# A change to a kernel

A Trainium2 kernel in Tile for eight cores. Each change is traced through the code before it is run; then its result is given, and at the end why.

## The reference

~~~python
import numpy as np
import jax
import jax.numpy as jnp
def _softmax(x, axis=-1):
    return jax.nn.softmax(x, axis=axis)
def _gelu(x):
    return jax.nn.gelu(x, approximate=True)
def _silu(x):
    return jax.nn.silu(x)
def _sigmoid(x):
    return jax.nn.sigmoid(x)
def _layernorm(x, axis=-1, eps=1e-05):
    m = jnp.mean(x, axis=axis, keepdims=True)
    v = jnp.var(x, axis=axis, keepdims=True)
    return (x - m) / jnp.sqrt(v + eps)
def _scatter_add(tgt, idx, src, axis=0):
    return tgt.at[idx].add(src)
def _segment_sum(src, seg, n):
    return jax.ops.segment_sum(src, seg, n)
kernel_name = 'mk_xattn_ffn_d1_seqx_r4_0defcc'
def setup_float32(seed: int=0):
    np.random.seed(seed)
    _w = jnp.asarray
    def _rec_inputs():
        import jax
        import jax.numpy as jnp
        _rk = jax.random.key(0)
        x = 7.22e-05 + 1 * jax.random.normal(jax.random.fold_in(_rk, 1), (64, 128, 256), jnp.float32)
        _lenS = 128 - jax.random.randint(jax.random.fold_in(_rk, 7), (64,), 0, max(1, 128 // 4) + 1, jnp.int32)
        _lenS2 = 128 - jax.random.randint(jax.random.fold_in(_rk, 8), (64,), 0, max(1, 128 // 4) + 1, jnp.int32)
        _ctx_768P = jax.random.normal(jax.random.fold_in(_rk, 11), (64, 16, 192), jnp.float32)
        _ctx_768c = jax.random.dirichlet(jax.random.fold_in(_rk, 511), 0.3 * jnp.ones((16,), jnp.float32), (64, 128))
        _ctx_768t = jnp.einsum('bsk,bkd->bsd', _ctx_768c, _ctx_768P)
        _ctx_768t = _ctx_768t * jax.lax.rsqrt(jnp.mean(jnp.square(_ctx_768t)) + 1e-12) * 0.953939
        ctx_768 = -0.000191848 + 0.999787 * (_ctx_768t + 0.3 * jax.random.normal(jax.random.fold_in(_rk, 611), (64, 128, 192), jnp.float32))
        return (x, ctx_768)
    x, ctx_768 = _rec_inputs()
    def _L0_xattn_setup():
        import jax, jax.numpy as jnp
        import numpy as np
        HEADS = 16
        DIM_HEAD = 64
        QUERY_DIM = 256
        CONTEXT_DIM = 192
        INNER = HEADS * DIM_HEAD
        SCALE = DIM_HEAD ** (-0.5)
        key = jax.random.key(0)
        ks = jax.random.split(key, 7)
        B, Sq, Skv = (4, 512, 512)
        x = jax.random.normal(ks[0], (B, Sq, QUERY_DIM), dtype=jnp.float32)
        context = jax.random.normal(ks[1], (B, Skv, CONTEXT_DIM), dtype=jnp.float32)
        w_q = jax.random.normal(ks[2], (QUERY_DIM, INNER), dtype=jnp.float32) / np.sqrt(QUERY_DIM)
        w_k = jax.random.normal(ks[3], (CONTEXT_DIM, INNER), dtype=jnp.float32) / np.sqrt(CONTEXT_DIM)
        w_v = jax.random.normal(ks[4], (CONTEXT_DIM, INNER), dtype=jnp.float32) / np.sqrt(CONTEXT_DIM)
        w_o = jax.random.normal(ks[5], (INNER, QUERY_DIM), dtype=jnp.float32) / np.sqrt(INNER)
        b_o = jax.random.normal(ks[6], (QUERY_DIM,), dtype=jnp.float32) * 0.02
        return {'x': x, 'context': context, 'w_q': w_q, 'w_k': w_k, 'w_v': w_v, 'w_o': w_o, 'b_o': b_o}
    _L0_xattn_all = _L0_xattn_setup()
    _L0_xattn_in = {k: v for k, v in _L0_xattn_all.items() if k in ('w_q', 'w_k', 'w_v', 'w_o', 'b_o')}
    del _L0_xattn_all
    def _L0_ffn_setup():
        import jax, jax.numpy as jnp
        import numpy as np
        B, T, D, H, E = (4, 512, 256, 512, 8)
        TOP_K = int(E * 0.25)
        key = jax.random.key(0)
        ks = jax.random.split(key, 6)
        x = jax.random.normal(ks[0], (B, T, D), dtype=jnp.float32)
        gate = jax.random.normal(ks[1], (D, E), dtype=jnp.float32)
        W1 = jax.random.normal(ks[2], (E, D, H), dtype=jnp.float32) * D ** (-0.5)
        b1 = jnp.zeros((E, H), dtype=jnp.float32)
        W2 = jax.random.normal(ks[3], (E, H, D), dtype=jnp.float32) * H ** (-0.5)
        b2 = jnp.zeros((E, D), dtype=jnp.float32)
        return {'x': x, 'gate': gate, 'W1': W1, 'b1': b1, 'W2': W2, 'b2': b2}
    _L0_ffn_all = _L0_ffn_setup()
    _L0_ffn_in = {k: v for k, v in _L0_ffn_all.items() if k in ('gate', 'W1', 'b1', 'W2', 'b2')}
    del _L0_ffn_all
    return {'x': x, 'ctx_768': ctx_768, 'L0_xattn_w_q': _L0_xattn_in['w_q'], 'L0_xattn_w_k': _L0_xattn_in['w_k'], 'L0_xattn_w_v': _L0_xattn_in['w_v'], 'L0_xattn_w_o': _L0_xattn_in['w_o'], 'L0_xattn_b_o': _L0_xattn_in['b_o'], 'L0_ffn_gate': _L0_ffn_in['gate'], 'L0_ffn_W1': _L0_ffn_in['W1'], 'L0_ffn_b1': _L0_ffn_in['b1'], 'L0_ffn_W2': _L0_ffn_in['W2'], 'L0_ffn_b2': _L0_ffn_in['b2']}
def reference_float32(x, ctx_768, L0_xattn_w_q, L0_xattn_w_k, L0_xattn_w_v, L0_xattn_w_o, L0_xattn_b_o, L0_ffn_gate, L0_ffn_W1, L0_ffn_b1, L0_ffn_W2, L0_ffn_b2):
    import jax
    import jax.numpy as jnp
    def _L0_xattn_ref(x, context, w_q, w_k, w_v, w_o, b_o):
        import jax, jax.numpy as jnp
        import numpy as np
        HEADS = 16
        DIM_HEAD = 64
        QUERY_DIM = 256
        CONTEXT_DIM = 192
        INNER = HEADS * DIM_HEAD
        SCALE = DIM_HEAD ** (-0.5)
        B, Sq, _ = x.shape
        Skv = context.shape[1]
        q = (x @ w_q).reshape(B, Sq, HEADS, DIM_HEAD).transpose(0, 2, 1, 3)
        k = (context @ w_k).reshape(B, Skv, HEADS, DIM_HEAD).transpose(0, 2, 1, 3)
        v = (context @ w_v).reshape(B, Skv, HEADS, DIM_HEAD).transpose(0, 2, 1, 3)
        sim = jnp.einsum('bhid,bhjd->bhij', q, k) * SCALE
        attn = jax.nn.softmax(sim, axis=-1)
        out = jnp.einsum('bhij,bhjd->bhid', attn, v)
        out = out.transpose(0, 2, 1, 3).reshape(B, Sq, INNER)
        return out @ w_o + b_o
    def _L0_ffn_ref(x, gate, W1, b1, W2, b2):
        import jax, jax.numpy as jnp
        import numpy as np
        B, T, D, H, E = (4, 512, 256, 512, 8)
        TOP_K = int(E * 0.25)
        raw_gate = jax.nn.softmax(jnp.einsum('btd,de->bte', x, gate), axis=-1)
        topk_scores, topk_idx = jax.lax.top_k(raw_gate, TOP_K)
        mask = jax.nn.one_hot(topk_idx, E, dtype=raw_gate.dtype).sum(axis=-2)
        gate_topk = mask * raw_gate
        gate_topk = gate_topk / jnp.maximum(gate_topk.sum(axis=-1, keepdims=True), 1e-12)
        h = jax.nn.relu(jnp.einsum('btd,edh->beth', x, W1) + b1[None, :, None, :])
        expert_out = jnp.einsum('beth,ehd->betd', h, W2) + b2[None, :, None, :]
        out = jnp.einsum('bte,betd->btd', gate_topk, expert_out)
        return out
    x = x + _L0_xattn_ref(_layernorm(x, axis=-1), ctx_768, L0_xattn_w_q, L0_xattn_w_k, L0_xattn_w_v, L0_xattn_w_o, L0_xattn_b_o)
    x = x + _L0_ffn_ref(_layernorm(x, axis=-1), L0_ffn_gate, L0_ffn_W1, L0_ffn_b1, L0_ffn_W2, L0_ffn_b2)
    return x
_drawn_inputs = setup_float32
def setup_float32(seed=0):
    import zlib
    import numpy as np
    out = dict(_drawn_inputs(seed))
    spreads = {'L0_ffn_b1': (0.0, 0.1), 'L0_ffn_b2': (0.0, 0.1)}
    factors = {}
    for name, (base, spread) in spreads.items():
        noise = np.random.default_rng([zlib.crc32(name.encode()), seed]).standard_normal(out[name].shape)
        drawn = base * np.exp(spread * noise) if base else spread * noise
        out[name] = jnp.asarray(drawn.astype(out[name].dtype))
    for name, factor in factors.items():
        out[name] = (out[name] * factor).astype(out[name].dtype)
    return out
def setup_inputs():
    return {k: jnp.asarray(v).astype(jnp.bfloat16) for k, v in setup_float32(0).items()}
def reference(**inputs):
    out = reference_float32(**{k: v.astype(jnp.float32) for k, v in inputs.items()})
    return jax.tree.map(lambda v: v.astype(jnp.bfloat16), out)
~~~

## The kernel

This version passes the check below. Lines that stand in the diff are not repeated here, as marked.

~~~python
from concourse import bass, mybir
from concourse.libnrt import PhysicalAddress, get_dma_mask_from_physical, logical_to_physical_core_id
from concourse.masks import make_identity
BF = mybir.dt.bfloat16
F32 = mybir.dt.float32
I32 = mybir.dt.int32
U32 = mybir.dt.uint32
ACTF = mybir.ActivationFunctionType
OP = mybir.AluOpType
AX = mybir.AxisListType
ET = mybir.EngineType
GROUPS = [list(range(8))]
def input_shard_spec():
    d = ("core_a", "core_b", "hbm")
    return {"x": (d, None, None), "ctx_768": (d, None, None)}
def kernel(tc, ins, outs):
    nc = tc.nc
    x, ctx = ins["x"], ins["ctx_768"]
    wq, wk, wv, wo, bo = (ins["L0_xattn_" + n] for n in ("w_q", "w_k", "w_v", "w_o", "b_o"))
    gate, W1, b1, W2, b2 = (ins["L0_ffn_" + n] for n in ("gate", "W1", "b1", "W2", "b2"))
    out = outs[0]
    with (
        tc.sbuf_pool(name="c", bufs=1) as C,
        tc.sbuf_pool(name="w", bufs=2) as W,
        tc.psum_pool(name="ps", bufs=1) as PS,
    ):
        def wide(shape, dt):
            return PS.tile(shape, dt, tag="wide", bufs=2, name="ps_wide")
        def bank(shape, dt):
            return PS.tile(shape, dt, tag="bank", bufs=4, name="ps_bank")
        flip = [0]
        def evac(o, i):
            flip[0] ^= 1
            if flip[0]:
                nc.vector.tensor_copy(out=o, in_=i)
            else:
                nc.scalar.copy(out=o, in_=i)
        ident = C.tile([128, 128], BF, name="ident")
        nc.vector.memset(ident[:], 0.0)
        nc.gpsimd.affine_select(out=ident[:], in_=ident[:], compare_op=OP.not_equal, fill=1.0, base=0,
# ... lines 41 to 71 stand in the diff
        def layernorm(dst, src, n, eng):
            st_ = W.tile([128, n, 6], F32, name="st%d" % n)
            mv = W.tile([128, n, 2], F32, name="mv%d" % n)
            rs = W.tile([128, n], F32, name="rs%d" % n)
            for i in range(n):
                nc.vector.bn_stats(out=st_[:, i, :], in_=src[:, i, :])
            for i in range(n):
                nc.vector.bn_aggr(out=mv[:, i, :], in_=st_[:, i, :])
            nc.gpsimd.tensor_scalar(out=rs[:], in0=mv[:, :, 1], scalar1=1e-5, scalar2=None, op0=OP.add)
            nc.gpsimd.tensor_tensor(out=rs[:], in0=rs[:], in1=mhalf[:, 0:n], op=OP.pow)
# ... lines 82 to 163 stand in the diff
            atf = at[:].rearrange("p c d -> p (c d)")
# ... lines 165 to 190 stand in the diff
                po = bank([128, 2, 256], F32)
                for i in range(2):
                    b = 4 * s + 2 * j + i
                    for m in range(8):
                        nc.tensor.matmul(po[:, i, :], lhsT=aT[:, m, b * 128:b * 128 + 128], rhs=wos[:, m, :], start=m == 0, stop=False)
                    nc.tensor.matmul(po[:, i, :], lhsT=ones[0:1, :], rhs=bos[:], start=False, stop=True)
                nc.vector.tensor_tensor(out=x2[:, 2 * j:2 * j + 2, :], in0=po[:], in1=xs[:, 4 * s + 2 * j:4 * s + 2 * j + 2, :], op=OP.add)
                yield
            y = M_.tile([128, 4, 256], BF, name="y")
            layernorm(y, x2, 4, nc.vector)
            py = bank([128, 2, 512], BF)
            for i in range(4):
                for k in range(2):
                    nc.tensor.transpose(py[:, k, i * 128:i * 128 + 128], y[:, i, k * 128:k * 128 + 128], ident[:])
            yT = M_.tile([128, 2, 512], BF, name="yT")
            nc.scalar.copy(out=yT[:], in_=py[:])
            yield
            pl = bank([128, 4, 8], F32)
            for i in range(4):
                for k in range(2):
                    nc.tensor.matmul(pl[:, i, :], lhsT=yT[:, k, i * 128:i * 128 + 128], rhs=gts[:, k, :], start=k == 0, stop=k == 1)
            L = M_.tile([128, 4, 8], F32, name="L")
            nc.vector.tensor_copy(out=L[:], in_=pl[:])
            mx = M_.tile([128, 4, 8], F32, name="mx")
            ix = M_.tile([128, 4, 8], U32, name="ix")
            for i in range(4):
                nc.vector.max(out=mx[:, i, :], in_=L[:, i, :])
            for i in range(4):
                nc.vector.max_index(out=ix[:, i, :], in_max=mx[:, i, :], in_values=L[:, i, :])
            ixf = M_.tile([128, 4, 2], F32, name="ixf")
            nc.vector.tensor_copy(out=ixf[:], in_=ix[:, :, 0:2])
            OH = M_.tile([128, 8, 8], F32, name="OH")
            LT = M_.tile([128, 8, 8], F32, name="LT")
            i8 = iota8[:].unsqueeze(1).broadcast_to([128, 8, 8])
            ixb = ixf[:].rearrange("p a (k o) -> p (a k) o", o=1).broadcast_to([128, 8, 8])
            nc.vector.tensor_tensor(out=OH[:], in0=i8, in1=ixb, op=OP.is_equal)
            nc.vector.tensor_tensor(out=LT[:], in0=i8, in1=ixb, op=OP.is_gt)
            MM = M_.tile([128, 4, 16], BF, name="MM")
            nc.vector.tensor_tensor(out=MM[:, :, 0:8], in0=LT[:, 0::2, :], in1=LT[:, 1::2, :], op=OP.add)
            nc.vector.tensor_tensor(out=MM[:, :, 8:16], in0=OH[:, 0::2, :], in1=OH[:, 1::2, :], op=OP.add)
            pp = bank([128, 72], F32)
            for i in range(4):
                o = pp[:, 8 * i:8 * i + 8]
                f = i - i % 2
                nc.tensor.matmul(o, lhsT=ones[:], rhs=MM[:, f, 0:8], start=True, stop=False)
                nc.tensor.matmul(o, lhsT=ones[:], rhs=MM[:, f + 1, 0:8], start=False, stop=False)
                if i % 2:
                    nc.tensor.matmul(o, lhsT=ones[:], rhs=MM[:, f, 8:16], start=False, stop=False)
                nc.tensor.matmul(o, lhsT=upper[:], rhs=MM[:, i, 8:16], start=False, stop=True)
            for j in range(2):
                for i in range(2):
                    nc.tensor.matmul(pp[:, 32 + 16 * j:48 + 16 * j], lhsT=ones[:], rhs=MM[:, 2 * j + i, :], start=i == 0, stop=i == 1)
            for i in range(4):
                nc.tensor.matmul(pp[:, 64:72], lhsT=ones[:], rhs=MM[:, i, 8:16], start=i == 0, stop=i == 3)
            yield
            ci = M_.tile([1, 32], I32, name="ci")
            nc.vector.tensor_scalar(out=ci[:, 0:8], in0=pp[0:1, 64:72], scalar1=1.0, scalar2=None, op0=OP.max)
            nc.vector.tensor_copy(out=ci[:, 8:24].rearrange("p (j e) -> p j e", j=2),
                                  in_=pp[0:1, 32:64].rearrange("p (j e) -> p j e", j=2)[:, :, 0:8])
            nc.vector.tensor_copy(out=ci[:, 24:32], in_=pp[0:1, 40:48])
            sl = M_.tile([128, 8, 8], F32, name="sl")
            nc.vector.tensor_tensor(out=sl[:].rearrange("p (i k) e -> p i k e", k=2),
                                    in0=pp[:, 0:32].rearrange("p (i e) -> p i e", e=8).unsqueeze(2).broadcast_to([128, 4, 2, 8]),
# ... lines 254 to 266 stand in the diff
                        nc.tensor.matmul(px[:], lhsT=y[:, 2 * j + i, k * 128:k * 128 + 128], rhs=S0[:, i, :], start=i == 0, stop=i == 1)
                    nc.scalar.copy(out=xg[2 * s + j][:, k, 0:512], in_=px[:])
                yield
# ... lines 270 to 276 stand in the diff
            nc.vector.tensor_tensor(out=T2[:], in0=E[:, :, 0], in1=E[:, :, 1], op=OP.add)
# ... lines 278 to 301 stand in the diff
            _, v = nc.values_load_multi_w_load_instructions(
                ci[0:1, 8:24], engines=[ET.DVE, ET.Pool], min_val=0, max_val=512, skip_runtime_bounds_check_because=why)
            _, ca = nc.values_load_multi_w_load_instructions(
                ci[0:1, 24:32], engines=[ET.DVE, ET.Pool], min_val=0, max_val=256, skip_runtime_bounds_check_because=why)
            sa, sb = v[0:8], v[8:16]
            regs = {}
            for eng in (nc.tensor, nc.vector, nc.scalar):
                rs = [eng.shape_register(8 * s + e) for e in range(8)]
                regs[eng] = rs
                for q in range(0, 8, 4):
                    eng.move_shape(rs[q:q + 4], [[(1, w[e])] for e in range(q, q + 4)])
# ... lines 313 to 322 stand in the diff
                        m = 2 * m2 + mi
                        for k in range(2):
                            nc.tensor.matmul(ph[:, mi, :].shape_from_register(rp), lhsT=W1s[:, e, k, m * 128:m * 128 + 128],
                                             rhs=xe[:, k, :].shape_from_register(rp), start=k == 0, stop=k == 1)
                        if mi == 0 or m2 == 0:
                            nc.scalar.activation(out=hT[:, m, :].shape_from_register(ra), in_=ph[:, mi, :].shape_from_register(ra),
                                                 func=ACTF.Relu, bias=b1f[:, e, m:m + 1])
                        else:
# ... lines 331 to 337 stand in the diff
                        nc.tensor.matmul(pe_[:].shape_from_register(rp), lhsT=W2s[:, e, k, d * 128:d * 128 + 128],
                                         rhs=hT[:, k, :].shape_from_register(rp), start=k == 0, stop=k == 3)
                    if d:
                        nc.vector.tensor_scalar(out=oe_[:, d, 0:512].shape_from_register(rv), in0=pe_[:].shape_from_register(rv),
                                                scalar1=b2f[:, e, d:d + 1], scalar2=None, op0=OP.add)
# ... lines 343 to 402 stand in the diff
~~~

## The check

Each version is built for the chip and then run in the instruction-level simulator with its race detector on. The run must end, and the outputs must be finite and agree with the reference within bounds. A version can fail by a data race, a semaphore race, a deadlock, NaN or inf, wrong values, a read of memory that it has not written, or a refusal by the build. The simulator fills memory that was never written with NaN and refuses most reads of bytes that still belong to an earlier tile. Tile gives a tile its slot at its first write; tiles of one tag take their slots in the order in which the code first writes them, while other ready work may be reordered; a deadlock over slots is found when the kernel is built.

## Change 1, to the kernel above

~~~diff
--- before.py
+++ after.py
@@ -41,31 +41,45 @@
                                 pattern=[[-1, 128]], channel_multiplier=1)
         mhalf = C.tile([128, 8], F32, name="mhalf")
         nc.vector.memset(mhalf[:], -0.5)
-        A_ = tc.sbuf_pool(name="att", bufs=1)
-        AT = A_.__enter__()
+        wos = C.tile([128, 8, 256], BF, name="wos")
+        bos = C.tile([1, 256], BF, name="bos")
+        gts = C.tile([128, 2, 8], BF, name="gts")
+        b1s = C.tile([32, 128], BF, name="b1s")
+        b2s = C.tile([16, 128], BF, name="b2s")
+        W1s = C.tile([128, 8, 2, 512], BF, name="W1s")
+        W2s = C.tile([128, 8, 4, 256], BF, name="W2s")
         xs = C.tile([128, 8, 256], BF, name="xs")
-        cs = AT.tile([128, 8, 192], BF, name="cs")
-        wqs = AT.tile([128, 2, 1024], BF, name="wqs")
-        wks = AT.tile([96, 2, 1024], BF, name="wks")
-        wvs = AT.tile([96, 2, 1024], BF, name="wvs")
-        for s in range(2):
-            nc.sync.dma_start(out=cs[:, 4 * s:4 * s + 4, :], in_=ctx[4 * s:4 * s + 4].rearrange("b p d -> p b d"))
-            nc.scalar.dma_start(out=xs[:, 4 * s:4 * s + 4, :], in_=x[4 * s:4 * s + 4].rearrange("b p d -> p b d"))
+        every = C.tile([128, 2, 8, 512], BF, name="every")
+        every_d = nc.dram_tensor("every_d", [2, 8, 128, 512], BF)
+        aT = C.tile([128, 8, 1024], BF, name="aT")
+        RI = C.tile([128, 128], F32, name="RI")
+        P1_ = tc.sbuf_pool(name="proj", bufs=1)
+        P1 = P1_.__enter__()
+        QB_ = tc.sbuf_pool(name="qkv1", bufs=1, side="right")
+        QB = QB_.__enter__()
+        QA_ = tc.sbuf_pool(name="qkv0", bufs=1, side="right")
+        QA = QA_.__enter__()
+        qT = [p.tile([128, 8, 512], BF, name="qT") for p in (QA, QB)]
+        kT = [p.tile([128, 8, 512], BF, name="kT") for p in (QA, QB)]
+        va = [p.tile([128, 4, 16, 65], BF, name="va") for p in (QA, QB)]
+        cs = P1.tile([128, 8, 192], BF, name="cs")
+        wqs = P1.tile([128, 2, 1024], BF, name="wqs")
+        wks = P1.tile([96, 2, 1024], BF, name="wks")
+        wvs = P1.tile([96, 2, 1024], BF, name="wvs")
+        def half_load(eng, dst, src, s):
+            eng.dma_start(out=dst[:, 4 * s:4 * s + 4, :], in_=src[4 * s:4 * s + 4].rearrange("b p d -> p b d"))
+        half_load(nc.sync, cs, ctx, 0)
+        half_load(nc.scalar, xs, x, 0)
         nc.sync.dma_start(out=wks[:], in_=wk[:, :].rearrange("(k p) n -> p k n", p=96))
         nc.scalar.dma_start(out=wqs[:], in_=wq[:, :].rearrange("(k p) n -> p k n", p=128))
         nc.sync.dma_start(out=wvs[:], in_=wv[:, :].rearrange("(k p) n -> p k n", p=96))
-        wos = C.tile([128, 8, 256], BF, name="wos")
+        half_load(nc.sync, cs, ctx, 1)
+        half_load(nc.sync, xs, x, 1)
         nc.sync.dma_start(out=wos[:], in_=wo[:, :].rearrange("(m p) n -> p m n", p=128))
-        bos = C.tile([1, 256], BF, name="bos")
         nc.sync.dma_start(out=bos[:], in_=bo[:].unsqueeze(0))
-        gts = C.tile([128, 2, 8], BF, name="gts")
         nc.sync.dma_start(out=gts[:], in_=gate[:, :].rearrange("(k p) e -> p k e", p=128))
-        b1s = C.tile([32, 128], BF, name="b1s")
         nc.sync.dma_start(out=b1s[:], in_=b1[:, :].rearrange("e (m p) -> (e m) p", p=128))
-        b2s = C.tile([16, 128], BF, name="b2s")
         nc.sync.dma_start(out=b2s[:], in_=b2[:, :].rearrange("e (m p) -> (e m) p", p=128))
-        W1s = C.tile([128, 8, 2, 512], BF, name="W1s")
-        W2s = C.tile([128, 8, 4, 256], BF, name="W2s")
         for e in range(0, 8, 2):
             nc.sync.dma_start(out=W1s[:, e:e + 2], in_=W1[e:e + 2].rearrange("e (k p) n -> p e k n", p=128))
             nc.sync.dma_start(out=W2s[:, e:e + 2], in_=W2[e:e + 2].rearrange("e (k p) n -> p e k n", p=128))
@@ -82,82 +96,63 @@
             for i in range(n):
                 eng.tensor_scalar(out=dst[:, i, :], in0=src[:, i, :], scalar1=mv[:, i, 0:1],
                                   scalar2=rs[:, i:i + 1], op0=OP.subtract, op1=OP.mult)
-        xh = AT.tile([128, 8, 256], BF, name="xh")
-        xT = AT.tile([128, 2, 1024], BF, name="xT")
-        cT = AT.tile([96, 2, 1024], BF, name="cT")
-        va = AT.tile([128, 8, 16, 65], BF, name="va")
-        for s in range(2):
+        xT = P1.tile([128, 2, 1024], BF, name="xT")
+        cT = P1.tile([96, 2, 1024], BF, name="cT")
+        def prep_c(s):
             pc = bank([96, 2, 512], BF)
             for t in range(4):
                 for k in range(2):
                     nc.tensor.transpose(pc[:, k, t * 128:t * 128 + 128], cs[:, 4 * s + t, 96 * k:96 * k + 96], ident[:])
             nc.scalar.copy(out=cT[:, :, 512 * s:512 * s + 512], in_=pc[:])
-        for s in range(2):
-            layernorm(xh[:, 4 * s:4 * s + 4, :], xs[:, 4 * s:4 * s + 4, :], 4, nc.vector)
+        def prep_x(s):
+            xh = P1.tile([128, 4, 256], BF, name="xh")
+            layernorm(xh, xs[:, 4 * s:4 * s + 4, :], 4, nc.vector)
             pc = bank([128, 2, 512], BF)
             for t in range(4):
                 for k in range(2):
-                    nc.tensor.transpose(pc[:, k, t * 128:t * 128 + 128], xh[:, 4 * s + t, k * 128:k * 128 + 128], ident[:])
-            evac(xT[:, :, 512 * s:512 * s + 512], pc[:])
-        nc.gpsimd.memset(va[:, :, :, 64:65], 1.0)
-        ones = C.tile([128, 128], BF, name="ones")
-        nc.gpsimd.memset(ones[:], 1.0)
-        upper = C.tile([128, 128], BF, name="upper")
-        nc.gpsimd.affine_select(out=upper[:], in_=ones[:], compare_op=OP.is_gt, fill=0.0, base=0,
-                                pattern=[[1, 128]], channel_multiplier=-1)
-        iota = C.tile([128, 512], mybir.dt.int16, name="iota")
-        nc.gpsimd.iota(iota[:], [[1, 512]], base=0, channel_multiplier=0)
-        iota8 = C.tile([128, 8], F32, name="iota8")
-        nc.gpsimd.iota(iota8[:], [[1, 8]], base=0, channel_multiplier=0, allow_small_or_imprecise_dtypes=True)
-        xg, O, oe = [], [], []
-        for i in range(4):
-            xg.append(C.tile([128, 2, 768], BF, name="xg%d" % i))
-            O.append(C.tile([128, 2, 768], BF, name="O%d" % i))
-            nc.gpsimd.memset(xg[i][:, :, 512:768], 0.0)
-        for i in range(3):
-            oe.append(C.tile([128, 2, 768], BF, name="oe%d" % i))
-            nc.gpsimd.memset(oe[i][:], 0.0)
-        qT = AT.tile([128, 8, 1024], BF, name="qT")
-        kT = AT.tile([128, 8, 1024], BF, name="kT")
-        aT = C.tile([128, 8, 1024], BF, name="aT")
-        RI = C.tile([128, 128], F32, name="RI")
-        def proj_k(s, m):
+                    nc.tensor.transpose(pc[:, k, t * 128:t * 128 + 128], xh[:, t, k * 128:k * 128 + 128], ident[:])
+            nc.vector.tensor_copy(out=xT[:, :, 512 * s:512 * s + 512], in_=pc[:])
+        def proj_k(s, m, eng):
             p = bank([128, 512], F32)
             for k in range(2):
                 nc.tensor.matmul(p[:], lhsT=wks[:, k, m * 128:m * 128 + 128], rhs=cT[:, k, 512 * s:512 * s + 512], start=k == 0, stop=k == 1)
-            evac(kT[:, m, 512 * s:512 * s + 512], p[:])
-        def proj_q(s, m):
+            eng(out=kT[s][:, m, :], in_=p[:])
+        def proj_q(s, m, eng):
             p = bank([128, 512], F32)
             for k in range(2):
                 nc.tensor.matmul(p[:], lhsT=wqs[:, k, m * 128:m * 128 + 128], rhs=xT[:, k, 512 * s:512 * s + 512], start=k == 0, stop=k == 1)
-            evac(qT[:, m, 512 * s:512 * s + 512], p[:])
-        def proj_v(b, half):
+            eng(out=qT[s][:, m, :], in_=p[:])
+        def proj_v(s, t, half, eng):
+            b = 4 * s + t
             p = bank([128, 512], F32)
             for k in range(2):
                 nc.tensor.matmul(p[:], lhsT=cT[:, k, b * 128:b * 128 + 128], rhs=wvs[:, k, half * 512:half * 512 + 512], start=k == 0, stop=k == 1)
-            evac(va[:, b, 8 * half:8 * half + 8, 0:64], p[:].rearrange("p (a d) -> p a d", d=64))
+            eng(out=va[s][:, t, 8 * half:8 * half + 8, 0:64], in_=p[:].rearrange("p (a d) -> p a d", d=64))
+        on_dve, on_act = nc.vector.tensor_copy, nc.scalar.copy
         def proj(s, half):
             for t in range(4):
-                proj_k(s, 4 * half + t)
-                proj_q(s, 4 * half + t)
-                proj_v(4 * s + t, half)
-                yield
-        def attend(b, half):
-            bs = slice(b * 128, b * 128 + 128)
-            u = b * 2 + half
+                proj_k(s, 4 * half + t, on_act)
+                proj_q(s, 4 * half + t, on_dve)
+                proj_v(s, t, half, on_act)
+                yield
+        def front(s, t, half):
+            bs = slice(t * 128, t * 128 + 128)
             S = wide([128, 2, 4, 128], F32)
             for mm in range(4):
                 for p in range(2):
                     r = slice(64 * p, 64 * p + 64)
-                    nc.tensor.matmul(S[:, p, mm, :], lhsT=kT[r, 4 * half + mm, bs], rhs=qT[r, 4 * half + mm, bs], start=True, stop=True)
+                    nc.tensor.matmul(S[:, p, mm, :], lhsT=kT[s][r, 4 * half + mm, bs], rhs=qT[s][r, 4 * half + mm, bs], start=True, stop=True)
             P = W.tile([128, 2, 4, 128], BF, name="P")
             nc.scalar.activation(out=P[:], in_=S[:], func=ACTF.Exp, scale=0.125)
+            return P
+        def back(s, t, half, P):
+            u = (4 * s + t) * 2 + half
             at = W.tile([128, 8, 64], BF, name="at")
             for q in range(2):
                 Av = bank([128, 4, 65], F32)
                 for c in range(4):
                     h = 4 * q + c
-                    nc.tensor.matmul(Av[:, c, :], lhsT=P[:, h % 2, h // 2, :], rhs=va[:, b, 8 * half + h, :], start=True, stop=True)
+                    nc.tensor.matmul(Av[:, c, :], lhsT=P[:, h % 2, h // 2, :], rhs=va[s][:, t, 8 * half + h, :], start=True, stop=True)
                 ri = RI[:, 8 * u + 4 * q:8 * u + 4 * q + 4]
                 nc.vector.reciprocal(out=ri, in_=Av[:, :, 64])
                 nc.vector.tensor_tensor(out=at[:, 4 * q:4 * q + 4, :], in0=Av[:, :, 0:64], in1=ri.unsqueeze(2).broadcast_to([128, 4, 64]), op=OP.mult)
@@ -165,26 +160,88 @@
             pt = bank([128, 4, 128], BF)
             for mm in range(4):
                 nc.tensor.transpose(pt[:, mm, :], atf[:, mm * 128:mm * 128 + 128], ident[:])
-            nc.vector.tensor_copy(out=aT[:, 4 * half:4 * half + 4, bs], in_=pt[:])
+            b = 4 * s + t
+            nc.vector.tensor_copy(out=aT[:, 4 * half:4 * half + 4, b * 128:b * 128 + 128], in_=pt[:])
         quads = [(s, h) for s in range(2) for h in range(2)]
-        for _ in proj(*quads[0]):
-            pass
-        for q in range(4):
-            nxt = proj(*quads[q + 1]) if q < 3 else iter(())
-            for t in range(4):
-                attend(4 * quads[q][0] + t, quads[q][1])
+        def attention():
+            units = [(s, t, h) for s, h in quads for t in range(4)]
+            P = front(*units[0])
+            for i, u in enumerate(units):
+                if i % 4 == 0:
+                    nxt = proj(*quads[i // 4 + 1]) if i < 12 else iter(())
+                Pn = front(*units[i + 1]) if i < 15 and i % 4 < 3 else None
                 next(nxt, None)
+                back(*u, P)
+                if Pn is None and i < 15:
+                    Pn = front(*units[i + 1])
+                P = Pn
+                yield
+        def check_sums(s):
+            r = RI[:, 64 * s:64 * s + 64]
+            ok = W.tile([128, 64], BF, name="ok")
+            nc.vector.tensor_scalar(out=ok[:], in0=r, scalar1=1e25, scalar2=None, op0=OP.is_le)
+            ok2 = W.tile([128, 64], BF, name="ok2")
+            nc.vector.scalar_tensor_tensor(out=ok2[:], in0=r, scalar=1e-25, in1=ok[:], op0=OP.is_ge, op1=OP.mult)
+            pk = bank([1, 64], F32)
+            nc.tensor.matmul(pk[:], lhsT=ones[:, 0:1], rhs=ok2[:], start=True, stop=True)
+            sm = W.tile([1, 1], F32, name="sm")
+            nc.vector.tensor_reduce(out=sm[:], in_=pk[:], axis=AX.X, op=OP.add)
+            bad = W.tile([1, 1], I32, name="bad")
+            nc.vector.tensor_scalar(out=bad[:], in0=sm[:], scalar1=-1.0, scalar2=8192.0, op0=OP.mult, op1=OP.add)
+            return bad
+        def guard(s, bad):
+            _, v = nc.values_load_multi_w_load_instructions(
+                bad[0:1, 0:1], engines=[ET.PE, ET.DVE, ET.Activation, ET.Pool, ET.SP], min_val=0, max_val=8192,
+                skip_runtime_bounds_check_because="a count of 8192 sums")
+            with tc.If(v[0] > 0):
+                shifted(s)
+        def shifted(s):
+            with tc.For_i(0, 4, 1) as t:
+                qt = W.tile([128, 8, 128], BF, name="qt", bufs=1)
+                kt = W.tile([128, 8, 128], BF, name="kt", bufs=1)
+                vt = W.tile([128, 16, 65], BF, name="vt", bufs=1)
+                nc.vector.tensor_copy(out=qt[:], in_=qT[s][:, :, bass.ds(t * 128, 128)])
+                nc.vector.tensor_copy(out=kt[:], in_=kT[s][:, :, bass.ds(t * 128, 128)])
+                nc.vector.tensor_copy(out=vt[:], in_=va[s][:, bass.ds(t, 1), :, :].rearrange("p o h d -> p (o h) d"))
+                ao = W.tile([128, 16, 64], BF, name="ao", bufs=1)
+                for h in range(16):
+                    r = slice(64 * (h % 2), 64 * (h % 2) + 64)
+                    S = bank([128, 128], F32)
+                    nc.tensor.matmul(S[:], lhsT=qt[r, h // 2, :], rhs=kt[r, h // 2, :], start=True, stop=True)
+                    mx = W.tile([128, 1], F32, name="fmx")
+                    nc.vector.tensor_reduce(out=mx[:], in_=S[:], axis=AX.X, op=OP.max)
+                    nc.vector.tensor_scalar(out=mx[:], in0=mx[:], scalar1=-0.125, scalar2=None, op0=OP.mult)
+                    sm = W.tile([128, 1], F32, name="fsm")
+                    Pr = W.tile([128, 128], BF, name="fP")
+                    nc.scalar.activation(out=Pr[:], in_=S[:], func=ACTF.Exp, scale=0.125, bias=mx[:], accum_out=sm[:])
+                    nc.vector.reciprocal(out=sm[:], in_=sm[:])
+                    nc.vector.tensor_scalar(out=Pr[:], in0=Pr[:], scalar1=sm[:], scalar2=None, op0=OP.mult)
+                    pt = bank([128, 128], BF)
+                    nc.tensor.transpose(pt[:], Pr[:], ident[:])
+                    PT = W.tile([128, 128], BF, name="fPT")
+                    nc.vector.tensor_copy(out=PT[:], in_=pt[:])
+                    pa = bank([128, 64], F32)
+                    nc.tensor.matmul(pa[:], lhsT=PT[:], rhs=vt[:, h, 0:64], start=True, stop=True)
+                    nc.vector.tensor_copy(out=ao[:, h, :], in_=pa[:])
+                aof = ao[:].rearrange("p c d -> p (c d)")
+                for m2 in range(2):
+                    pt = bank([128, 4, 128], BF)
+                    for mm in range(4):
+                        m = 4 * m2 + mm
+                        nc.tensor.transpose(pt[:, mm, :], aof[:, m * 128:m * 128 + 128], ident[:])
+                    nc.vector.tensor_copy(out=aT[:, 4 * m2:4 * m2 + 4, bass.ds(512 * s + t * 128, 128)], in_=pt[:])
         b1f = C.tile([128, 8, 4], F32, name="b1f")
         b2f = C.tile([128, 8, 2], F32, name="b2f")
-        pb = bank([128, 48], BF)
-        nc.tensor.transpose(pb[:, 0:32], b1s[:], ident[0:32, 0:32])
-        nc.tensor.transpose(pb[:, 32:48], b2s[:], ident[0:16, 0:16])
-        nc.vector.tensor_copy(out=b1f[:].rearrange("p e m -> p (e m)"), in_=pb[:, 0:32])
-        nc.vector.tensor_copy(out=b2f[:].rearrange("p e m -> p (e m)"), in_=pb[:, 32:48])
-        A_.__exit__(None, None, None)
-        B_ = tc.sbuf_pool(name="moe", bufs=2)
-        M_ = B_.__enter__()
+        def biases():
+            pb = bank([128, 48], BF)
+            nc.tensor.transpose(pb[:, 0:32], b1s[:], ident[0:32, 0:32])
+            nc.tensor.transpose(pb[:, 32:48], b2s[:], ident[0:16, 0:16])
+            nc.vector.tensor_copy(out=b1f[:].rearrange("p e m -> p (e m)"), in_=pb[:, 0:32])
+            nc.vector.tensor_copy(out=b2f[:].rearrange("p e m -> p (e m)"), in_=pb[:, 32:48])
         st = {}
+        xg = [C.tile([128, 2, 768], BF, name="xg%d" % i) for i in range(4)]
+        O = [C.tile([128, 2, 768], BF, name="O%d" % i) for i in range(4)]
+        oe = [C.tile([128, 2, 512], BF, name="oe%d" % i) for i in range(2)]
         def route(s):
             x2 = M_.tile([128, 4, 256], F32, name="x2")
             for j in range(2):
@@ -254,13 +311,17 @@
                                     in1=OH[:].rearrange("p (i k) e -> p i k e", k=2), op=OP.mult)
             ss = M_.tile([128, 8], F32, name="ss")
             nc.vector.tensor_reduce(out=ss[:], in_=sl[:], axis=AX.X, op=OP.add)
+            hot, Ss = [], []
             for j in range(2):
                 S0 = M_.tile([128, 2, 512], BF, name="S0")
+                Ss.append(S0)
                 for i in range(2):
                     t = 2 * j + i
-                    a0 = M_.tile([128, 512], BF, name="a0")
-                    nc.vector.tensor_scalar(out=a0[:], in0=iota[:], scalar1=ss[:, 2 * t:2 * t + 1], scalar2=None, op0=OP.is_equal)
-                    nc.vector.scalar_tensor_tensor(out=S0[:, i, :], in0=iota[:], scalar=ss[:, 2 * t + 1:2 * t + 2], in1=a0[:], op0=OP.is_equal, op1=OP.add)
+                    a = [M_.tile([128, 512], BF, name="a%d" % k, bufs=4) for k in range(2)]
+                    for k in range(2):
+                        nc.vector.tensor_scalar(out=a[k][:], in0=iota[:], scalar1=ss[:, 2 * t + k:2 * t + k + 1], scalar2=None, op0=OP.is_equal)
+                    hot.append(a)
+                    nc.vector.tensor_tensor(out=S0[:, i, :], in0=a[0][:], in1=a[1][:], op=OP.add)
                 for k in range(2):
                     px = bank([128, 512], F32)
                     for i in range(2):
@@ -270,7 +331,7 @@
             E = M_.tile([128, 4, 8], F32, name="E")
             Z = M_.tile([128, 4], F32, name="Z")
             T2 = M_.tile([128, 4], F32, name="T2")
-            Gt = M_.tile([128, 4, 2], F32, name="Gt")
+            Gt = M_.tile([128, 4, 2], BF, name="Gt")
             nc.vector.tensor_tensor(out=E[:], in0=mx[:], in1=mx[:, :, 0:1].broadcast_to([128, 4, 8]), op=OP.subtract)
             nc.scalar.activation(out=E[:], in_=E[:], func=ACTF.Exp)
             nc.vector.tensor_reduce(out=Z[:], in_=E[:], axis=AX.X, op=OP.add)
@@ -278,24 +339,26 @@
             nc.vector.scalar_tensor_tensor(out=Z[:], in0=Z[:], scalar=1e-12, in1=T2[:], op0=OP.mult, op1=OP.max)
             nc.vector.reciprocal(out=Z[:], in_=Z[:])
             nc.vector.tensor_tensor(out=Gt[:], in0=E[:, :, 0:2], in1=Z[:].unsqueeze(2).broadcast_to([128, 4, 2]), op=OP.mult)
-            GT = M_.tile([128, 2, 4, 256], BF, name="GT")
+            gs = M_.tile([128, 2, 4], F32, name="gs")
+            GT = M2.tile([128, 2, 4, 256], BF, name="GT")
+            pgs = bank([128, 2, 4], F32)
+            for j in range(2):
+                for q in range(4):
+                    for n in range(4):
+                        nc.tensor.matmul(pgs[:, j, q:q + 1], lhsT=hot[2 * j + n // 2][n % 2][:, q * 128:q * 128 + 128],
+                                         rhs=Gt[:, 2 * j + n // 2, n % 2:n % 2 + 1], start=n == 0, stop=n == 3)
+            nc.vector.tensor_copy(out=gs[:], in_=pgs[:])
+            yield
             for j in range(2):
                 pg = bank([128, 4, 256], BF)
                 for i in range(2):
-                    t = 2 * j + i
-                    a = [M_.tile([128, 512], BF, name="g%d" % k) for k in range(2)]
-                    Sg = M_.tile([128, 512], BF, name="Sg")
-                    for k in range(2):
-                        nc.gpsimd.tensor_scalar(out=a[k][:], in0=iota[:], scalar1=ss[:, 2 * t + k:2 * t + k + 1],
-                                                scalar2=Gt[:, t, k:k + 1], op0=OP.is_equal, op1=OP.mult)
-                    nc.gpsimd.tensor_tensor(out=Sg[:], in0=a[0][:], in1=a[1][:], op=OP.add)
                     for q in range(4):
-                        nc.tensor.transpose(pg[:, q, i * 128:i * 128 + 128], Sg[:, q * 128:q * 128 + 128], ident[:])
+                        nc.tensor.transpose(pg[:, q, i * 128:i * 128 + 128], Ss[j][:, i, q * 128:q * 128 + 128], ident[:])
                 nc.scalar.copy(out=GT[:, j], in_=pg[:])
                 yield
-            st[s] = (x2, ci, GT)
+            st[s] = (x2, ci, GT, gs)
         def ffn(s):
-            x2, ci, GT = st[s]
+            x2, ci, GT, gs = st[s]
             why = "counts of 512 tokens"
             _, w = nc.values_load_multi_w_load_instructions(
                 ci[0:1, 0:8], engines=[ET.PE, ET.DVE, ET.Activation], min_val=1, max_val=512, skip_runtime_bounds_check_because=why)
@@ -313,10 +376,10 @@
             XA, XB, OA, OB = xg[2 * s], xg[2 * s + 1], O[2 * s], O[2 * s + 1]
             for e in range(8):
                 rp, rv, ra = regs[nc.tensor][e], regs[nc.vector][e], regs[nc.scalar][e]
-                xe = M_.tile([128, 2, 512], BF, name="xe", bufs=3)
+                xe = M2.tile([128, 2, 512], BF, name="xe", bufs=3)
                 nc.vector.tensor_copy(out=xe[:, :, 0:256], in_=XA[:, :, bass.ds(sa[e], 256)])
-                nc.vector.tensor_copy(out=xe[:, :, bass.ds(ca[e], 256)], in_=XB[:, :, bass.ds(sb[e], 256)])
-                hT = M_.tile([128, 4, 512], BF, name="hT", bufs=3)
+                (nc.gpsimd if e > 1 else nc.vector).tensor_copy(out=xe[:, :, bass.ds(ca[e], 256)], in_=XB[:, :, bass.ds(sb[e], 256)])
+                hT = M2.tile([128, 4, 512], BF, name="hT", bufs=2)
                 for m2 in range(2):
                     ph = wide([128, 2, 512], F32)
                     for mi in range(2):
@@ -331,7 +394,7 @@
                             nc.vector.tensor_scalar(out=hT[:, m, :].shape_from_register(rv), in0=ph[:, mi, :].shape_from_register(rv),
                                                     scalar1=b1f[:, e, m:m + 1], scalar2=0.0, op0=OP.add, op1=OP.max)
                 yield
-                oe_ = oe[e % 3]
+                oe_ = oe[e % 2]
                 for d in range(2):
                     pe_ = bank([128, 512], F32)
                     for k in range(4):
@@ -343,60 +406,122 @@
                     else:
                         nc.scalar.activation(out=oe_[:, d, 0:512].shape_from_register(ra), in_=pe_[:].shape_from_register(ra),
                                              func=ACTF.Identity, bias=b2f[:, e, d:d + 1])
-                nc.vector.tensor_copy(out=OA[:, :, bass.ds(sa[e], 256)], in_=oe_[:, :, 0:256])
+                (nc.gpsimd if e < 6 else nc.vector).tensor_copy(out=OA[:, :, bass.ds(sa[e], 256)], in_=oe_[:, :, 0:256])
                 nc.gpsimd.tensor_copy(out=OB[:, :, bass.ds(sb[e], 256)], in_=oe_[:, :, bass.ds(ca[e], 256)])
                 yield
         def combine(s, cc):
-            x2, ci, GT = st[s]
+            x2, ci, GT, gs = st[s]
             for j in range(2):
                 g = 2 * s + j
                 pr = bank([128, 4, 256], BF)
                 for q in range(4):
                     for d in range(2):
                         nc.tensor.transpose(pr[:, q, d * 128:d * 128 + 128], O[g][:, d, q * 128:q * 128 + 128], ident[:])
-                orow = M_.tile([128, 4, 256], BF, name="orow")
-                nc.scalar.copy(out=orow[:, 0:2], in_=pr[:, 0:2])
-                nc.vector.tensor_copy(out=orow[:, 2:4], in_=pr[:, 2:4])
+                orow = M2.tile([128, 4, 256], BF, name="orow")
+                for q in range(4):
+                    if q % 2:
+                        nc.vector.tensor_scalar(out=orow[:, q], in0=pr[:, q], scalar1=gs[:, j, q:q + 1], scalar2=None, op0=OP.mult)
+                    else:
+                        nc.scalar.activation(out=orow[:, q], in_=pr[:, q], func=ACTF.Copy, scale=gs[:, j, q:q + 1])
                 pf = bank([128, 2, 256], F32)
                 for i in range(2):
                     for q in range(4):
                         nc.tensor.matmul(pf[:, i, :], lhsT=GT[:, j, q, i * 128:i * 128 + 128], rhs=orow[:, q, :], start=q == 0, stop=q == 3)
-                nc.vector.tensor_tensor(out=ob[:, g, :].rearrange("p (i d) -> p i d", i=2), in0=pf[:], in1=x2[:, 2 * j:2 * j + 2, :], op=OP.add)
+                nc.vector.tensor_tensor(out=xs[:, 2 * g:2 * g + 2, :], in0=pf[:], in1=x2[:, 2 * j:2 * j + 2, :], op=OP.add)
                 send(g, cc)
                 yield
         def send(g, cc):
-            ov = out.rearrange("(r g i) p d -> g p r i d", i=2, g=4)[g]
+            ov = out.rearrange("(r g i) p d -> g i p r d", i=2, g=4)[g]
+            mine = xs[:, 2 * g:2 * g + 2, :].rearrange("p i d -> p (i d)")
             for arm in tc.SwitchCoreId([ET.Pool, ET.SP], n=128):
                 r = arm.logical % 8
                 if r:
                     tgt = logical_to_physical_core_id(arm.logical - r, arm.node_id_4, trn_type="TRN2")
                     pa = PhysicalAddress.from_phys(tgt)
-                    cc.remote_dma(every[:, g, r, :], ob[:, g, :], remote_sem=cc.sems[g], pid=pa.pnc, routing_id=pa.rid,
+                    dst = every_d[g, r] if g < 2 else every[:, g - 2, r, :]
+                    cc.remote_dma(dst, mine, remote_sem=cc.sems[g], pid=pa.pnc, routing_id=pa.rid,
                                   dma_engine_mask=get_dma_mask_from_physical(int(arm) % 128, tgt))
                 else:
                     n = 0
                     for q in range(1, 8):
                         src = logical_to_physical_core_id(arm.logical + q, arm.node_id_4, trn_type="TRN2")
                         n += bin(get_dma_mask_from_physical(src, int(arm) % 128)).count("1")
-                    nc.sync.dma_start(out=ov[:, 0], in_=ob[:, g, :].rearrange("p (i d) -> p i d", i=2))
-                    cc.wait_inc(cc.sems[g], n, acquire=[every[:, g]])
                     for i in range(2):
-                        nc.sync.dma_start(out=ov[:, 1:8, i], in_=every[:, g, 1:8, 256 * i:256 * i + 256])
-        ob = C.tile([128, 4, 512], BF, name="ob")
-        every = M_.tile([128, 4, 8, 512], BF, name="every", bufs=1)
-        def run(*streams):
-            streams = list(streams)
-            while streams:
-                for g in list(streams):
-                    if next(g, 0) == 0:
-                        streams.remove(g)
-        def chain(*streams):
-            for g in streams:
-                yield from g
-        with tc.collective(replica_groups=GROUPS, shared_outs=[every[:]], sems=4) as cc:
-            run(route(0))
-            cc.wait_entry_barrier(synchronizes=[every[:]])
-            run(route(1), ffn(0))
-            run(combine(0, cc), ffn(1))
-            run(combine(1, cc))
-        B_.__exit__(None, None, None)
+                        nc.sync.dma_start(out=ov[i, :, 0], in_=xs[:, 2 * g + i, :])
+                    cc.wait_inc(cc.sems[g], n, acquire=[every_d[g] if g < 2 else every[:, g - 2]])
+                    for i in range(2):
+                        h = slice(256 * i, 256 * i + 256)
+                        nc.sync.dma_start(out=ov[i, :, 1:8], in_=every_d[g, 1:8, :, h].rearrange("r p d -> p r d") if g < 2 else every[:, g - 2, 1:8, h])
+        prep_c(0)
+        prep_x(0)
+        for s in range(2):
+            nc.gpsimd.memset(va[s][:, :, :, 64:65], 1.0)
+        ones = C.tile([128, 128], BF, name="ones")
+        nc.gpsimd.memset(ones[:], 1.0)
+        upper = C.tile([128, 128], BF, name="upper")
+        nc.gpsimd.affine_select(out=upper[:], in_=ones[:], compare_op=OP.is_gt, fill=0.0, base=0,
+                                pattern=[[1, 128]], channel_multiplier=-1)
+        iota = C.tile([128, 512], mybir.dt.int16, name="iota")
+        nc.gpsimd.iota(iota[:], [[1, 512]], base=0, channel_multiplier=0)
+        iota8 = C.tile([128, 8], F32, name="iota8")
+        nc.gpsimd.iota(iota8[:], [[1, 8]], base=0, channel_multiplier=0, allow_small_or_imprecise_dtypes=True)
+        for i in range(4):
+            nc.gpsimd.memset(xg[i][:, :, 512:768], 0.0)
+        for i in range(2):
+            nc.gpsimd.memset(oe[i][:], 0.0)
+        for t in range(4):
+            proj_k(0, t, on_act)
+            proj_v(0, t, 0, on_act)
+        for t in range(4):
+            proj_q(0, t, on_dve)
+        prep_c(1)
+        prep_x(1)
+        def steps(g, n):
+            for _ in range(n):
+                if next(g, 0) == 0:
+                    return
+        att = attention()
+        steps(att, 8)
+        bad = check_sums(0)
+        biases()
+        steps(att, 2)
+        guard(0, bad)
+        QA_.__exit__(None, None, None)
+        M_ = tc.sbuf_pool(name="moe", bufs=2, side="right", reuse_waits="tile")
+        M_pool = M_
+        M_ = M_pool.__enter__()
+        r0 = route(0)
+        steps(r0, 2)
+        steps(att, 2)
+        P1_.__exit__(None, None, None)
+        M2_pool = tc.sbuf_pool(name="moe2", bufs=2, reuse_waits="tile")
+        M2 = M2_pool.__enter__()
+        with tc.collective(replica_groups=GROUPS, shared_outs=[every[:], every_d[:, :, :, :]], sems=4) as cc:
+            cc.wait_entry_barrier(synchronizes=[every[:], every_d[:, :, :, :]])
+            steps(r0, 3)
+            steps(att, 1)
+            steps(r0, 99)
+            steps(att, 1)
+            f0 = ffn(0)
+            steps(f0, 3)
+            steps(att, 1)
+            steps(f0, 3)
+            steps(att, 9)
+            bad = check_sums(1)
+            steps(f0, 3)
+            guard(1, bad)
+            r1 = route(1)
+            for _ in range(9):
+                steps(r1, 1)
+                steps(f0, 1)
+            steps(r1, 99)
+            c0 = combine(0, cc)
+            steps(c0, 1)
+            f1 = ffn(1)
+            steps(f1, 2)
+            steps(c0, 9)
+            steps(f1, 99)
+            steps(combine(1, cc), 9)
+        M2_pool.__exit__(None, None, None)
+        M_pool.__exit__(None, None, None)
+        QB_.__exit__(None, None, None)
~~~

### Trace

1. The diff, hunk by hunk.
 - Loads: `wos`, the gate and expert weights, `xs`, `every` ([128, 2, 8, 512]), `aT`, `RI` go into C. A DRAM tensor `every_d` [2, 8, 128, 512] is new. Pools `proj` (left), `qkv1` and `qkv0` (right) replace `att`.
 - Projections: per-half `qT`, `kT`, `va`; fixed evacuation engines; `attend` split into `front` and `back`.
 - `attention`, `check_sums`, `guard`, `shifted`, `biases` are new; `oe` becomes two tiles of 512 columns.
 - `route`: tags `a0`, `a1` (bufs=4), `Gt` in BF, `gs` and bank tile `pgs`.
 - `ffn`: some copies move to `nc.gpsimd`; `hT` bufs=2; `oe[e % 2]`.
 - `combine`: gates applied from `gs`, result into `xs`. `send`: groups 0 and 1 land in `every_d`, groups 2 and 3 in `every`.
 - Tail: new step schedule and pool exits.

2. Does it fit? C in bytes: `wos` 4096, W1s and W2s 32768, `xs` 4096, `every` 16384, `aT` 16384, `xg` and `O` 24576, `oe` 4096, small tiles about 3616, giving 106016. W is about 16300, mostly two P, two at and the four single `shifted` tiles. P1 is 25600; each qkv pool is 24704; `moe` is about 32128; `moe2` is 26624. First phase: 106016 + 16300 + 25600 + 49408 = 197324. With `moe` over QA and P1 live: 204748. With `moe2` over P1: 205772. The Trainium skill gives about 208 KiB usable, so about 7 KiB remain. PSUM: two `wide` tiles of two banks and four `bank` tiles make eight.

3. Are Q, K, V ready before use? `proj_k`, `proj_v`, `proj_q` run by hand for (0, half 0). At i=0 `proj(*quads[1])` starts, one step per unit; at i=3 `Pn` is None, so `next(nxt, None)` gives the fourth step before `front(*units[4])`. At i=8 to 11 proj(1,1) runs; unit 12 is fronted at the end of i=11. The calls before `P1_.__exit__` are 8+2+2 = 12 units, so the last read of `xT`, `cT` and the weights is already emitted. The `va` column 64 is memset before the first `back`. Heads: `P[:, h % 2, h // 2]` matches `S[:, p, mm]` with head 8*half+2*mm+p.

4. QA goes after `guard(0, bad)`, at 10 units. Units 0 to 7 are all of s=0, and `shifted(0)` is inside that guard. Nothing later names `qT[0]`, `kT[0]` or `va[0]`. Right-side exits nest: QA, then moe, then QB; left: P1, then moe2. `reuse_waits="tile"` is a builder option whose body is not printed.

5. Could the guard take the wrong branch? For s=0, u is 0 to 7, so `RI[:, 0:64]` is complete after 8 units. `ok2` is 1 everywhere when the reciprocals lie within 1e-25 and 1e25; `pk` gives 128 in each of 64 columns, sum 8192, and `bad` is 0. The value is exact in fp32. `ones` is memset earlier. The If is then skipped at run time, though the body must build. In it the operands are ordinary: `qt[r, ...]` and `kt[r, ...]` share start partition 0 or 64, `accum_out` is F32, transposes write BF into BF tiles, dynamic slices use `bass.ds`. At either guard no `bank` tile waits for a later read; `back` needs only P, already in SBUF.

6. Routing steps: `steps(r0, 2)` emits both x2 halves, needing `aT` of batches 0 to 3, done. `steps(r0, 3)` runs through the first S0 group; `GT` comes later, when `M2` exists. `a0` and `a1` have four slots and t runs 0 to 3, so all four are still held when `pgs` reads `hot[0..3]`. Two S0 tiles stay for the transposes, bufs=2. The second route writes them only after the first is finished. `pp` is held over one `r1`/`f0` interleave: that f0 step asks for at most two further banks, so four slots suffice and no cycle forms.

7. Does the moved gate keep the sum? `hot[t][k]` is token by slot and Gt is token by 1; `lhsT=hot[2 * j + n // 2][n % 2][:, q*128...]` contracts tokens, so `gs[slot, j, q]` is the gate of the one token in that slot. First n=0 starts, n=3 stops; each column's group finishes before the next start clears bits in the bank, and the skill's PSUM page says only bits, not data, are cleared. `GT` now holds plain ones, `orow` is scaled by slot: the same product, with Gt rounded to BF. That error is of the bf16 order.

8. Legality in `combine`: ACT `Copy` with a per-partition scale and DVE `tensor_scalar` both read BF from PSUM, which the PSUM page allows for any dtype. Both engines read one bank; Tile serialises a same-bank pair. No bias pointer is given to Copy.

9. Expert copies. `oe` is 512 wide: `ds(ca, 256)` with ca at most 256 ends at 512, inside. Both oe tiles are memset whole, so stale columns are finite. `OA` writes overlap by design: expert e+1 must land after e. With Pool for e<6 and DVE for 6 and 7, the order crosses engines at e=5 to 6; it is a write-after-write on one tile, which Tile tracks and waits for. Pool-to-Pool copies keep the same partitions, hence the same Q7 core. `sa`, `sb`, `ca` are loaded for DVE and Pool. No Pool operand is in PSUM. For xe, columns 0 to ca+256 are written and at most w are read. Counts of f0: 9 steps, then 9, against 16 yields, so it is finished before `combine(0, cc)`.

10. Reuse of `xs` as the output: `combine` writes batches 2g and 2g+1 of half s after `route(s)` has read that half. `combine(0)` touches 0 to 3 while route(1) read 4 to 7. The write-after-read is on a tracked tile. No later write hits rows being sent.

11. Sends. `mine` is [128, 512], matching `every_d[g, r]` and `every[:, g - 2, r, :]`. For r=0, `ov[i, :, 0]` is [p, d], and `ov[i, :, 1:8]` is [p, 7, d], matching both sources. Slot r of core r goes to batch 8r+2g+i, as the sharding needs. Each group has its own semaphore of four, and `wait_inc` acquires exactly the buffer read after it. Both buffers are in `shared_outs` and in `synchronizes`; the entry barrier precedes every send. Slot 0 is never written and never read. How a DRAM tensor's address is matched on the target core is inside the library, not printed. Core 0 waits only for senders, none of which waits on core 0 after the barrier, so no cycle.

12. Weighing: no read before a write, slot cycle or wrong index was found. Remaining doubts lie in builder behaviour: `every_d` as a remote destination, If and For_i inside the collective, register count. The riskiest new access is the remote write into `every_d`, closed by `shared_outs`, the entry barrier and `cc.wait_inc(..., acquire=[every_d[g] ...])`. The version is expected to pass.

Verdict before the run: it passes the check (chance of passing: 72 in 100).

### Result

The version passed the check.

## Why change 1 passed

A near version gave wrong values:

~~~text
AssertionError: relative error 2.668969e-01 > 2e-2
assert 0.26689692157415695 < 0.02
~~~

From that version to this one:

~~~diff
--- before.py
+++ after.py
@@ -240,6 +240,6 @@
             nc.vector.tensor_copy(out=b2f[:].rearrange("p e m -> p (e m)"), in_=pb[:, 32:48])
         st = {}
-        xg = [C.tile([128, 2, 768], BF, name="xg%d" % i) for i in range(2)]
-        O = [C.tile([128, 2, 768], BF, name="O%d" % i) for i in range(2)]
+        xg = [C.tile([128, 2, 768], BF, name="xg%d" % i) for i in range(4)]
+        O = [C.tile([128, 2, 768], BF, name="O%d" % i) for i in range(4)]
         oe = [C.tile([128, 2, 512], BF, name="oe%d" % i) for i in range(2)]
         def route(s):
@@ -327,5 +327,5 @@
                     for i in range(2):
                         nc.tensor.matmul(px[:], lhsT=y[:, 2 * j + i, k * 128:k * 128 + 128], rhs=S0[:, i, :], start=i == 0, stop=i == 1)
-                    nc.scalar.copy(out=xg[j][:, k, 0:512], in_=px[:])
+                    nc.scalar.copy(out=xg[2 * s + j][:, k, 0:512], in_=px[:])
                 yield
             E = M_.tile([128, 4, 8], F32, name="E")
@@ -374,5 +374,5 @@
                 for q in range(0, 8, 4):
                     eng.move_shape(rs[q:q + 4], [[(1, w[e])] for e in range(q, q + 4)])
-            XA, XB, OA, OB = xg[0], xg[1], O[0], O[1]
+            XA, XB, OA, OB = xg[2 * s], xg[2 * s + 1], O[2 * s], O[2 * s + 1]
             for e in range(8):
                 rp, rv, ra = regs[nc.tensor][e], regs[nc.vector][e], regs[nc.scalar][e]
@@ -417,5 +417,5 @@
                 for q in range(4):
                     for d in range(2):
-                        nc.tensor.transpose(pr[:, q, d * 128:d * 128 + 128], O[j][:, d, q * 128:q * 128 + 128], ident[:])
+                        nc.tensor.transpose(pr[:, q, d * 128:d * 128 + 128], O[g][:, d, q * 128:q * 128 + 128], ident[:])
                 orow = M2.tile([128, 4, 256], BF, name="orow")
                 for q in range(4):
@@ -466,6 +466,7 @@
         iota8 = C.tile([128, 8], F32, name="iota8")
         nc.gpsimd.iota(iota8[:], [[1, 8]], base=0, channel_multiplier=0, allow_small_or_imprecise_dtypes=True)
+        for i in range(4):
+            nc.gpsimd.memset(xg[i][:, :, 512:768], 0.0)
         for i in range(2):
-            nc.gpsimd.memset(xg[i][:, :, 512:768], 0.0)
             nc.gpsimd.memset(oe[i][:], 0.0)
         for t in range(4):
~~~

The easiest place to break is the overlap of the two halves. `for _ in range(9): steps(r1, 1); steps(f0, 1)` emits `route(1)` while `ffn(0)` still has experts to do. Nine `f0` steps precede it. The fifth and sixth `r1` steps write `xg` for half 1, and the 15th `f0` step, right after the sixth, emits the gather of expert 7 of half 0. Likewise `steps(f1, 2)` emits expert 0 of half 1 between the two steps of `combine(0, cc)`.

`xg[2 * s + j]`, `O[2 * s]` and `O[g]` keep the halves in separate tiles. The near version has two of each. There expert 7 of half 0 copies half 1's tokens, and expert 0 of half 1 writes 256 columns of `O[1]` from `sb[0]` = 0 before `combine(0)` reads it for `j` = 1.

Tile orders accesses to one tile as the code writes them, so no race is reported: values are finite but wrong, as `0.26689692157415695 < 0.02` shows. How the error divides between the two overwrites is not run. The deciding rule comes from the code: a buffer carried between streams must not be rewritten, in program order, before its last reader.

The trace in hindsight. The forecast was right. Step 9 came nearest: it counts `ffn(0)` at "9 steps, then 9, against 16 yields", which places its end before `combine(0, cc)`, but it never asks what `route(1)` writes meanwhile, so the separation by `2 * s` was left unclosed. Step 10 makes that test for `xs` and step 6 for the S0 tiles; none makes it for `xg` and `O`. Recounted, the 106016 bytes of C, the 205772 peak (to within a few hundred bytes, since W is rounded) and the 12 units before `P1_.__exit__` hold. Steps 4 and 11 rested on unprinted code, `reuse_waits="tile"` and the library's address matching; step 12 doubted `every_d` as a destination and the control flow inside the collective. The pass settles these for the simulator, save the body of `shifted`, which by step 5 is built but skipped at run time; the chip is not run.

To carry over. When a change interleaves the streams of two halves, number the yields and check, for each buffer passed between stages, that no write of the next half to the same bytes is emitted before the last read of the previous one. Tile keeps the written order of conflicting accesses to one tile, so such a slip in tiles like `xg` and `O` gives wrong values rather than a race.
